# A change to a kernel

A Trainium2 kernel in raw Bass. Each change is traced through the code before it is run; then its result is given, and at the end why.

## The inputs

From the reference program:

~~~python
kernel_name = 'mk_macaron_d1_jaxref_r8_6a0c5b'
_drawn_inputs = setup_inputs
def setup_inputs(seed: int=0):
    np.random.seed(seed)
    _w = jnp.asarray
    def _L0_attn_setup():
        import jax, jax.numpy as jnp
        import numpy as np
        D_MODEL = 128
        NUM_HEADS = 16
        HEAD_DIM = D_MODEL // NUM_HEADS
        key = jax.random.key(seed)
        ks = jax.random.split(key, 9)
        B, S = (2, 256)
        s = 1.0 / np.sqrt(D_MODEL)
        return {'x': jax.random.normal(ks[0], (B, S, D_MODEL), dtype=jnp.float32), 'Wq': jax.random.normal(ks[1], (D_MODEL, D_MODEL), dtype=jnp.float32) * s, 'bq': jnp.zeros((D_MODEL,), dtype=jnp.float32), 'Wk': jax.random.normal(ks[2], (D_MODEL, D_MODEL), dtype=jnp.float32) * s, 'bk': jnp.zeros((D_MODEL,), dtype=jnp.float32), 'Wv': jax.random.normal(ks[3], (D_MODEL, D_MODEL), dtype=jnp.float32) * s, 'bv': jnp.zeros((D_MODEL,), dtype=jnp.float32), 'Wo': jax.random.normal(ks[4], (D_MODEL, D_MODEL), dtype=jnp.float32) * s, 'bo': jnp.zeros((D_MODEL,), dtype=jnp.float32)}
    _L0_attn_in = _L0_attn_setup()
    def _L0_ffn_setup():
        import jax, jax.numpy as jnp
        import numpy as np
        D_MODEL, D_FF, N_EXPERTS, TOP_K = (128, 512, 8, 2)
        BATCH, SEQ = (2, 256)
        key = jax.random.key(seed)
        ks = jax.random.split(key, 10)
        s = 0.02
        return {'x': jax.random.normal(ks[0], (BATCH, SEQ, D_MODEL), jnp.float32), 'Wg': jax.random.normal(ks[1], (D_MODEL, N_EXPERTS), jnp.float32) * s, 'W1': jax.random.normal(ks[2], (N_EXPERTS, D_MODEL, D_FF), jnp.float32) * s, 'b1': jnp.zeros((N_EXPERTS, D_FF), jnp.float32), 'W2': jax.random.normal(ks[3], (N_EXPERTS, D_FF, D_MODEL), jnp.float32) * s, 'b2': jnp.zeros((N_EXPERTS, D_MODEL), jnp.float32), 'Ws1': jax.random.normal(ks[4], (D_MODEL, D_FF), jnp.float32) * s, 'bs1': jnp.zeros((D_FF,), jnp.float32), 'Ws2': jax.random.normal(ks[5], (D_FF, D_MODEL), jnp.float32) * s, 'bs2': jnp.zeros((D_MODEL,), jnp.float32)}
    _L0_ffn_in = _L0_ffn_setup()
    _d = {'L0_attn_x': _L0_attn_in['x'], 'L0_attn_Wq': _L0_attn_in['Wq'], 'L0_attn_bq': _L0_attn_in['bq'], 'L0_attn_Wk': _L0_attn_in['Wk'], 'L0_attn_bk': _L0_attn_in['bk'], 'L0_attn_Wv': _L0_attn_in['Wv'], 'L0_attn_bv': _L0_attn_in['bv'], 'L0_attn_Wo': _L0_attn_in['Wo'], 'L0_attn_bo': _L0_attn_in['bo'], 'L0_ffn_Wg': _L0_ffn_in['Wg'], 'L0_ffn_W1': _L0_ffn_in['W1'], 'L0_ffn_b1': _L0_ffn_in['b1'], 'L0_ffn_W2': _L0_ffn_in['W2'], 'L0_ffn_b2': _L0_ffn_in['b2'], 'L0_ffn_Ws1': _L0_ffn_in['Ws1'], 'L0_ffn_bs1': _L0_ffn_in['bs1'], 'L0_ffn_Ws2': _L0_ffn_in['Ws2'], 'L0_ffn_bs2': _L0_ffn_in['bs2']}
    _x0 = _d['L0_attn_x']
    _d['L0_attn_x'] = jax.random.normal(jax.random.fold_in(jax.random.key(seed), 1), (8, 512, 128), dtype=_x0.dtype)
    del _x0
    return _d
def setup_inputs(seed=0):
    import zlib
    import numpy as np
    out = dict(_drawn_inputs(seed))
    spreads = {'L0_attn_bq': (0.0, 0.724),
     'L0_attn_bk': (0.0, 0.8),
     'L0_attn_bv': (0.0, 0.1),
     'L0_attn_bo': (0.0, 0.1),
     'L0_ffn_b1': (0.0, 0.38),
     'L0_ffn_b2': (0.0, 0.1),
     'L0_ffn_bs1': (0.0, 0.281),
     'L0_ffn_bs2': (0.0, 0.1)}
    factors = {}
    for name, (base, spread) in spreads.items():
        noise = np.random.default_rng([zlib.crc32(name.encode()), seed]).standard_normal(out[name].shape)
        drawn = base * np.exp(spread * noise) if base else spread * noise
        out[name] = jnp.asarray(drawn.astype(out[name].dtype))
    for name, factor in factors.items():
        out[name] = (out[name] * factor).astype(out[name].dtype)
    return out
~~~

## The kernel

This version passes the check below. Parts that the changes do not touch are left out, as marked.

~~~python
from contextlib import ExitStack
import concourse.bass as bass
from concourse import mybir
F32 = mybir.dt.float32
F32R = mybir.dt.float32r
BF16 = mybir.dt.bfloat16
U32 = mybir.dt.uint32
I32 = mybir.dt.int32
ALU = mybir.AluOpType
ACT = mybir.ActivationFunctionType
AX = mybir.AxisListType
P = 128
def wait(eng, sem, value):
    if not isinstance(value, int) or value > 0:
        eng.wait_ge(sem, value)
def exists(k, count):
    return not isinstance(k, int) or 0 <= k < count
# ... lines 18 to 26 left out
def macaron(nc, x_in, Wq, bq, Wk, bk, Wv, bv, Wo, bo, Wg, W1, b1, W2, b2, Ws1, bs1, Ws2, bs2, out):
    BATCH, SEQ, D = x_in.shape
# ... lines 29 to 33 left out
    T = BATCH * SEQ
    NT = T // P
    QT = SEQ // P
    BLK = 512
    SUB = BLK // P
    FC = F // P
    NSH = T // BLK
# ... lines 41 to 47 left out
    R = H // G
# ... lines 49 to 60 left out
    with ctx:
        def sb(name, shape, dt=F32):
            return ctx.enter_context(nc.sbuf_tensor("sb_" + name, shape, dt))
        def sem(name):
            return ctx.enter_context(nc.semaphore(name))
# ... lines 66 to 81 left out
        xn = sb("xn", [P, NT, D])
        bn = sb("bn", [P, 2, 2, QT, 6]); mv = sb("mv", [P, 2, 2, QT, 2])
        vare = sb("vare", [P, 2, QT]); rstd = sb("rstd", [P, 2, 2, QT])
        xT = sb("xT", [P, 2 * NSH, BLK], F32R)
        xT_hi, xT_lo = xT[:, 0:NSH, :], xT[:, NSH:2 * NSH, :]
# ... lines 87 to 100 left out
        x_rows_sb = sb("x_rows", [P, 2, SUB, D])
# ... lines 102 to 107 left out
        yT = sb("yT", [P, 2, BLK]); y_rows = sb("y_rows", [P, 2, SUB, D])
# ... lines 109 to 115 left out
        k_st = xT[:, :, :].rearrange("p (g r) n -> p g r n", r=R)
# ... lines 117 to 123 left out
        ctx_n = sb("ctx_n", [P, QT, D]); ctxT = sb("ctxT", [P, SEQ])
        nmax = sb("nmax", [P, 2, R, QT]); nmax_parts = sb("nmax_parts", [P, 2, R, 2, QT])
        nmaxT = sb("nmaxT", [R * 2 * QT, P], F32R)
        bank = ctx.enter_context(nc.psum_tensor("banks", [P, 8, BLK], F32))
        const_in = sem("const_in"); aside = sem("aside"); x_first = sem("x_first"); x_loaded = sem("x_loaded")
        wg_in = sem("wg_in"); wg_parts = sem("wg_parts")
        pool_const = sem("pool_const"); dve_const = sem("dve_const"); pads_zero = sem("pads_zero")
        out_done = sem("out_done")
        def sems(tag, names):
            return {n: sem(f"{n}_{tag}") for n in names.split()}
        rt, sh, ex = [], [], []
        for f in range(2):
            s = sems(f"route{f}", "stats mv var rstd xn xT_ps xT_hi xT_lo logit_ps logits maths hot count_ps counted "
                                  "rows results gap exp blk filled combined")
            s["picked"] = sem2(f"picked_{f}"); s["scattered"] = sem2(f"scattered_{f}")
            rt.append(s)
            for kind, group in (("shared", sh), ("expert", ex)):
                s = sems(f"{kind}{f}", "h_ps relu h_hi h_lo h_used yT rows_ps rows")
# ... lines 142 to 146 left out
        at = sems("att", "init biased stats mv var rstd xn nmax_parts s_ps s_read st_ps probs pv_ps ctx_raw rden "
                         "nmaxT_ps nmaxT turn_ps turned ctxT_ps ctxT o_ps added v_ps v xT_ps xT q_ps q k_ps k "
                         "qk_z qk_hi")
        kept = sem("kept")
# ... lines 151 to 159 left out
        def pe_turn(pe, s, t, rows, to):
            for j in range(SUB):
                mm = pe.transpose(to[:, j * P:(j + 1) * P], rows[:, j, :], ident[:, :])
            mm.then_inc(s["xT_ps"], 1)
        def pe_turn_all(pe, s, before):
            pe.wait_ge(before["rows"], NEX)
            for t in range(NSH):
                pe.wait_ge(s["xT_lo"], NSH + t - 1)
                pe_turn(pe, s, t, xn[:, SUB * t:SUB * (t + 1), :], bank[:, t % 2, :])
            pe.wait_ge(s["xT_lo"], 2 * NSH)
        def pe_logits(pe, s, o, xT_hi, xT_lo):
            for j in range(SUB):
# ... lines 172 to 184 left out
        def pe_route(pe):
            s = rt[0]
            for t in range(-1, NSH):
                if t + 1 < NSH:
                    pe.wait_ge(s["xn"], SUB * (t + 2))
                    wait(pe, s["xT_lo"], t)
                    pe_turn(pe, s, t + 1, xn[:, SUB * (t + 1):SUB * (t + 2), :], bank[:, (t + 1) % 2, :])
                if t >= 0:
                    pe.wait_ge(s["hot"], t + 1)
                    wait(pe, s["counted"], t)
                    pe_count(pe, s, bank[:, COUNT_BANK, :])
                if t + 1 < NSH:
                    pe.wait_ge(s["xT_lo"], t + 2)
                    wait(pe, s["logits"], t + 1)
                    pe_logits(pe, s, bank[:, LOGIT_BANK, :], xT_hi[:, t + 1, :], xT_lo[:, t + 1, :])
        def pe_blocks(pe, s, count, routed):
# ... lines 201 to 204 left out
            def turn_x(k, par, half):
                pe.wait_ge(s["loaded"][par], 48 * (half + 1))
                wait(pe, s["x_lo"], k)
                for j in range(SUB):
                    mm = pe.transpose(bank[:, T_BANK, j * P:(j + 1) * P], x_rows_sb[:, par, j, :], ident[:, :])
                mm.then_inc(s["x_ps"], 1)
            def hidden(k, par, c):
# ... lines 212 to 216 left out
                else:
                    kk = k if isinstance(k, int) else None
                    at_k = slice(k, k + 1) if kk is not None else bass.ds(k, 1)
# ... lines 220 to 222 left out
                wait(pe, s["h_lo"], FC * (k - 1) + c + 1)
                product(bank[:, H_BANK + c, :], wh, wl, xh, xl, True, True).then_inc(s["h_ps"], 1)
            def output(k, par, c):
# ... lines 226 to 231 left out
                if c == 0:
                    wait(pe, s["yT"], k - 1)
                pe.wait_ge(s["h_lo"], FC * k + c + 1)
                product(bank[:, O_BANK + par, :], wh, wl, h_hi[:, c, :], h_lo[:, c, :],
                        c == 0, c == FC - 1).then_inc(s["h_used"], 1)
            def turn_y(k, par):
                pe.wait_ge(s["yT"], k + 1)
                wait(pe, s["rows"], k)
                for j in range(SUB):
                    mm = pe.transpose(bank[:, Y_BANK, j * P:(j + 1) * P], yT[:, par, j * P:(j + 1) * P], ident[:, :])
                mm.then_inc(s["rows_ps"], 1)
            def body(k, par, half):
                for c in range(FC):
                    if exists(k, count):
                        hidden(k, par, c)
                    if exists(k - 1, count):
                        output(k - 1, 1 - par, c)
                    if c == 1 and routed and exists(k + 1, count):
                        turn_x(k + 1, 1 - par, half + par)
                    if c == 2 and exists(k - 2, count):
# ... lines 252 to 254 left out
            steps(pe, 0, count + 2, 2, count - 2, body)
        def act_turned(act, s, before):
            for t in range(NSH):
                act.wait_ge(s["xT_ps"], before + t + 1)
                act.activation(xT_hi[:, t, :], bank[:, t % 2, :], ACT.Copy).then_inc(s["xT_hi"], 1)
        def act_gates(act, s):
            act.wait_ge(s["counted"], NSH)
            act.activation(gap[:, :], gap[:, :], ACT.Exp).then_inc(s["exp"], 1)
        def act_blocks(act, s, f, count, routed):
            def expert(k):
                at_k = slice(k, k + 1) if isinstance(k, int) else bass.ds(k, 1)
                return act.value_load(blk_e[0:1, at_k], min_val=0, max_val=E - 1)
            def x_hi(k, par):
                act.wait_ge(s["x_ps"], k + 1)
                wait(act, s["h_ps"], FC * (k - 1))
                act.activation(xb_hi[:, par, :], bank[:, T_BANK, :], ACT.Copy).then_inc(s["x_hi"], 1)
            def relu(k, c, e):
                bias = bs1_col[:, c:c + 1] if e is None else b1_col[:, bass.ds(e * FC + c, 1)]
                act.wait_ge(s["h_ps"], FC * k + c + 1)
                act.activation(bank[:, H_BANK + c, :], bank[:, H_BANK + c, :], ACT.Relu, bias=bias)\
                   .then_inc(s["relu"], 1)
            def hi(k, c):
                act.wait_ge(s["relu"], FC * k + c + 1)
                wait(act, s["h_used"], FC * (k - 1) + c + 1)
                act.activation(h_hi[:, c, :], bank[:, H_BANK + c, :], ACT.Copy).then_inc(s["h_hi"], 1)
            def y(k, par):
                e = expert(k) if routed else None
                bias = bs2_col[:, 0:1] if e is None else b2_col[:, bass.ds(e, 1)]
                act.wait_ge(s["h_used"], FC * (k + 1))
                wait(act, s["rows_ps"], k - 1)
                act.activation(yT[:, par, :], bank[:, O_BANK + par, :], ACT.Identity, bias=bias)\
                   .then_inc(s["yT"], 1)
            def body(k, par, half):
                if exists(k, count):
                    e = expert(k) if routed else None
                    for c in range(FC):
                        relu(k, c, e)
                        if c == 1 and routed and exists(k + 1, count):
                            x_hi(k + 1, 1 - par)
                        hi(k, c)
                if exists(k - 1, count):
# ... lines 296 to 299 left out
            steps(act, 0, count + 1, 2, count - 2, body)
        def tile(k, j=0):
            return slice(k + j, k + j + 1) if isinstance(k, int) else bass.ds(k + j, 1)
        def kind(s):
            return 1 if s is at else 0
        def entry(b):
            return slice(b * QT, (b + 1) * QT) if isinstance(b, int) else bass.ds(b * QT, QT)
# ... lines 307 to 311 left out
        def dve_aggregate(dve, s, t, par):
            dve.wait_ge(s["stats"], QT * (t + 1))
            wait(dve, s["xn"], QT * (t - 1))
# ... lines 315 to 317 left out
        def pool_rstd(pool, s, t, par):
            k = kind(s)
            pool.wait_ge(s["mv"], QT * (t + 1))
            wait(pool, s["rstd"], t)
# ... lines 322 to 324 left out
        def dve_norm(dve, s, t, par, to, j):
            k = kind(s)
            if j == 0:
                dve.wait_ge(s["rstd"], t + 1)
            dve.tensor_scalar(to[:, j, :], X[:, tile(t * QT, j), :].rearrange("p o d -> p (o d)"),
                              mv[:, k, par, j, 0:1], rstd[:, k, par, j:j + 1], ALU.subtract, ALU.mult)\
               .then_inc(s["xn"], 1)
# ... lines 332 to 335 left out
        MATHS_ALL = MATHS * NSH
        def dve_top(dve, s, b, o, i):
# ... lines 338 to 341 left out
            elif i == 1:
# ... lines 343 to 346 left out
            elif i == 2:
# ... lines 348 to 351 left out
            elif i == 3:
# ... lines 353 to 355 left out
            elif i == 4:
# ... lines 357 to 360 left out
            elif i == 5:
# ... lines 362 to 364 left out
        def dve_place(dve, s, b, o, i):
# ... lines 366 to 373 left out
            elif i == 1:
# ... lines 375 to 377 left out
            elif i == 2:
                dve.wait_ge(s["maths"], done + 2)
                dve.tensor_reduce(row_f[:, entry(b), :], hot[:, :, :, :], AX.X, ALU.add).then_inc(s["maths"], 1)
            elif i == 3:
                dve.wait_ge(s["maths"], done + 3)
                dve.tensor_copy(row_i[:, entry(b), :], row_f[:, entry(b), :]).then_inc(s["rows"], 1)
        def dve_blocks_of(dve, s):
# ... lines 385 to 390 left out
            dve.wait_ge(s["counted"], NSH)
# ... lines 392 to 403 left out
            dve.tensor_tensor(blk_at[:, :], blk_f[:, :], iota_b[:, :], ALU.add).then_inc(s["blk"], 1)
            then(dve.tensor_tensor(shift[:, :], blocks_upto[:, :], blocks[:, :], ALU.subtract))
            then(dve.tensor_scalar(shift[:, :], shift[:, :], float(BLK), None, ALU.mult))
            then(dve.tensor_tensor(shift[:, :], shift[:, :], region_start[:, :], ALU.subtract))
            then(dve.tensor_tensor(of_expert, wide(iota_e[:, :], 2 * NT, 1),
                                   wide(top_f[:, :, :].rearrange("p t j -> p (t j)"), E, 2), ALU.is_equal))
            then(dve.tensor_tensor(of_expert, of_expert, wide(shift[:, :], 2 * NT, 1), ALU.mult))
            then(dve.tensor_reduce(top_f[:, :, :].rearrange("p t j -> p (t j)"), of_expert, AX.X, ALU.add))
            dve.wait_ge(s["rows"], NSH)
            dve.tensor_tensor(result_i[:, :, :], row_f[:, :, :], top_f[:, :, :], ALU.add).then_inc(s["results"], 1)
        def dve_gates(dve, s):
            dve.wait_ge(s["exp"], 1)
            dve.tensor_scalar(gate[:, 1, :], gap[:, :], 1.0, 2.0, ALU.add, ALU.mult).then_inc(s["gap"], 1)
            dve.wait_ge(s["gap"], 1)
            dve.reciprocal(gate[:, 0, :], gate[:, 1, :]).then_inc(s["gap"], 1)
            dve.wait_ge(s["gap"], 2)
            dve.tensor_tensor(gate[:, 1, :], gate[:, 0, :], gap[:, :], ALU.mult).then_inc(s["gap"], 1)
# ... lines 421 to 431 stand in the diff
                    dve_aggregate(dve, s, t + 2, t % 2)
# ... lines 433 to 441 stand in the diff
                if 0 <= t + 1 < NSH:
                    dve_xT_lo(dve, s, t + 1)
            dve_blocks_of(dve, s)
            dve_gates(dve, s)
        def dve_shared_weights(dve):
            dve.wait_ge(const_in, 16 * LOADS)
            dve.tensor_copy(ws1_hi[:, :, :], ws1_raw.rearrange("d (p c) -> d c p", c=FC)).then_inc(dve_const, 1)
            dve.tensor_copy(ws2_hi[:, :, :].rearrange("p c d -> p (c d)"), ws2_raw).then_inc(dve_const, 1)
            dve.tensor_scalar(bqs_col[:, :], bq_col[:, :], SCALE, None, ALU.mult).then_inc(dve_const, 1)
            dve.wait_ge(dve_const, 8)
            dve.tensor_tensor(ws1_lo[:, :, :], ws1_raw.rearrange("d (p c) -> d c p", c=FC),
                              ws1_hi[:, :, :].bitcast(F32), ALU.subtract).then_inc(dve_const, 1)
            dve.tensor_tensor(ws2_lo[:, :, :].rearrange("p c d -> p (c d)"), ws2_raw,
                              ws2_hi[:, :, :].rearrange("p c d -> p (c d)").bitcast(F32), ALU.subtract)\
               .then_inc(dve_const, 1)
        def dve_xT_lo(dve, s, t, before=0):
            dve.wait_ge(s["xT_hi"], before + t + 1)
            dve.tensor_tensor(xT_lo[:, t, :], bank[:, t % 2, :], xT_hi[:, t, :].bitcast(F32), ALU.subtract)\
               .then_inc(s["xT_lo"], 1)
        def dve_blocks(dve, s, count, routed):
            def w1(k, par, half):
                dve.wait_ge(s["loaded"][par], 48 * (half + 1))
                wait(dve, s["h_ps"], FC * (k - 1))
                dve.tensor_copy(w1_hi[:, par, :, :], w1_raw[:, par, :].rearrange("d (p c) -> d c p", c=FC))\
                   .then_inc(s["w1_hi"], 1)
            def w2(k, par, half):
                dve.wait_ge(s["loaded"][par], 48 * (half + 1))
                wait(dve, s["h_used"], FC * (k - 1))
                dve.tensor_copy(w2_hi[:, par, :, :].rearrange("p c d -> p (c d)"), w2_raw[:, par, :])\
                   .then_inc(s["w2_hi"], 1)
            def x_lo(k, par):
                dve.wait_ge(s["x_hi"], k + 1)
                dve.tensor_tensor(xb_lo[:, par, :], bank[:, T_BANK, :], xb_hi[:, par, :].bitcast(F32), ALU.subtract)\
                   .then_inc(s["x_lo"], 1)
            def h_low(k, c):
                dve.wait_ge(s["h_hi"], FC * k + c + 1)
                dve.tensor_tensor(h_lo[:, c, :], bank[:, H_BANK + c, :], h_hi[:, c, :].bitcast(F32), ALU.subtract)\
                   .then_inc(s["h_lo"], 1)
            def rows(k, par, half):
                dve.wait_ge(s["rows_ps"], k + 1)
                if routed:
                    wait(dve, s["stored"][par], 16 * half)
                    dve.tensor_copy(y_rows[:, par, :, :].rearrange("p s d -> p (s d)"), bank[:, Y_BANK, :])\
                       .then_inc(s["rows"], 1)
                else:
                    at_k = slice(k * SUB, (k + 1) * SUB) if isinstance(k, int) else bass.ds(k * SUB, SUB)
# ... lines 488 to 493 stand in the diff
                        w2(k, par, half)
                    h_low(k, 0)
                    if routed and exists(k + 1, count):
                        w1(k + 1, 1 - par, half + par)
                    h_low(k, 1)
                    if routed and exists(k + 1, count):
                        x_lo(k + 1, 1 - par)
                    h_low(k, 2)
# ... lines 502 to 511 stand in the diff
            steps(dve, 0, count + 2, 2, count - 2, body)
        def dve_combine(dve, s, t, par, half, i):
            e, j = i // QT, i % QT
            if i == 0:
                dve.wait_ge(s["picked"][par], 16 * 2 * QT * (half + 1))
            x = X[:, tile(t * QT, j), :].rearrange("p o d -> p (o d)")
            if e:
                dve.wait_ge(s["combined"], 2 * QT * t + j + 1)
            dve.scalar_tensor_tensor(x, picked[:, par, j, e, :], gate[:, e, tile(t * QT, j)], x,
                                     ALU.mult, ALU.add).then_inc(s["combined"], 1)
            if i == 2 * QT - 1:
                dve.wait_ge(s["combined"], 2 * QT * (t + 1))
        def pool_scatter(pool, f, b, rows):
            s = rt[f]
            if f == 0 and b == 0:
                pool.wait_ge(pads_zero, 16)
            pool.wait_ge(s["rows"], b + 1)
            for t in range(QT):
                for j in range(2):
                    pool.indirect_dma_start(xs, bass.IndirectOffsetOnAxis(ap=row_i[:, QT * b + t, j:j + 1], axis=0),
                                            rows[:, t, :], None).then_inc(s["scattered"][b % 2], 16)
        def pool_route(pool):
            for t in range(-2, NSH + 1):
                if t + 2 < NSH:
                    pool_rstd(pool, rt[0], t + 2, t % 2)
                if t >= 1:
                    pool_scatter(pool, 0, t - 1, xn[:, QT * (t - 1):QT * t, :])
        def pool_weights(pool, s, count):
# ... lines 540 to 548 left out
            def body(k, par, half):
                w2(k, par)
                if exists(k + 1, count):
                    w1(k + 1, 1 - par)
                if s is ex[0] and isinstance(k, int):
                    if k == 0:
                        pool.wait_ge(sh[0]["h_ps"], FC * NSH)
                    g = k if k < 2 else k - count + 4
# ... lines 557 to 563 left out
            steps(pool, 0, count, 2, count - 2, body)
        def pool_gather(pool, f, t):
# ... lines 566 to 570 left out
            wait(pool, s["combined"], 2 * QT * (t - 1))
# ... lines 572 to 576 left out
        def sp_blocks(sp, s, f, count):
            def load(k, par, half):
                at_k = slice(k, k + 1) if isinstance(k, int) else bass.ds(k, 1)
                e = sp.value_load(blk_e[0:1, at_k], min_val=0, max_val=E - 1)
                rows_k = bass.ds(sp.value_load(blk_at[0:1, at_k], min_val=0, max_val=ROWS // BLK - 1) * BLK, BLK)
                wait(sp, s["w1_lo"], k - 1)
                wait(sp, s["w2_lo"], k - 1)
                wait(sp, s["x_ps"], k - 1)
# ... lines 585 to 591 left out
            def store(k, par):
                rows_k = slice(k * BLK, (k + 1) * BLK) if isinstance(k, int) else bass.ds(k * BLK, BLK)
                sp.wait_ge(s["rows"], k + 1)
                alone(sp)
                sp.dma_start(ys[rows_k, :].rearrange("(s p) d -> p s d", p=P), y_rows[:, par, :, :])\
                  .then_inc(s["stored"][par], 16)
            def body(k, par, half):
                if exists(k, count):
                    load(k, par, half)
                if exists(k - 4, count):
                    store(k - 4, par)
            sp.wait_ge(rt[f]["maths"], MATHS_ALL + 2)
            for e in range(E):
                used = sp.value_load(size_i[0:1, e:e + 1], min_val=0, max_val=T)
                sp.dma_start(xs[bass.ds(used + e * REGION, BLK), :], zero_rows).then_inc(rt[f]["filled"], 16)
            sp.wait_ge(rt[f]["blk"], 1)
# ... lines 608 to 615 stand in the diff
        STEPS = G * QT * R
        MISC = {2: ("logit", -2, 0), 36: ("count", -2, 0), 62: ("rT", -1, 0),
                6: ("nmaxT", 0, 1), 10: ("turn", -1, G - 1), 14: ("ctxT", -1, 0), 18: ("o", -1, 0),
                22: ("nmaxT", 0, 2), 26: ("turn", 0, 0), 30: ("v", 1, 0), 34: ("xT", 2, 0),
                38: ("nmaxT", 0, 3), 42: ("turn", 0, 1), 46: ("q", 2, 0), 50: ("k", 2, 0),
                54: ("nmaxT", 1, 0), 58: ("turn", 0, 2)}
        for name, (made, read) in dict(rT=("xT_ps", "xT_lo"), logit=("logit_ps", "logits"),
                                       count=("count_ps", "counted")).items():
            at[name + "_ps"], at[name] = rt[1][made], rt[1][read]
        READ = {"rT": "rT", "logit": "logit", "count": "count", "nmaxT": "nmaxT", "turn": "turned", "ctxT": "ctxT", "o": "added", "v": "v", "xT": "xT", "q": "q", "k": "k"}
        def number(what, b, g):
            return G * b + g + 1 if what in ("nmaxT", "turn") else b + 1
        def present(t, what, db, g):
            return exists(t + db, BATCH)
        def misc_before(t, step):
            keys = sorted(MISC)
            i, u = keys.index(step), t
            while True:
                i -= 1
                if i < 0:
                    i, u = len(keys) - 1, (u - 1 if isinstance(u, int) else t - 1)
                    if isinstance(u, int) and u < FIRST_ROUND:
                        return None
                what, db, g = MISC[keys[i]]
                if present(u, what, db, g):
                    return what, number(what, u + db, g)
# ... lines 642 to 644 left out
        def heads(ap, r, rows):
            return ap[RP * r:RP * r + rows]
        def pe_attention(pe):
            def scores(b, j):
# ... lines 649 to 651 left out
                if j % 2 == 0:
                    wait(pe, at["s_read"], STEPS // 2 * b + j // 2 - 1)
                mm = pe.matmul(bank[:, S_BANK + j % 4, :], q_st[:, g, qt * P:(qt + 1) * P], k_st[:, g, r, :],
# ... lines 655 to 657 left out
            def scores_t(b, s):
# ... lines 659 to 661 left out
                wait(pe, at["probs"], STEPS * b + s - 1)
                pe.matmul(bank[:, ST_BANK + s % 2, :], k_st[:, g, r, kt * P:(kt + 1) * P],
                          q_st[:, g, :], start=True, stop=True).then_inc(at["st_ps"], 1)
            def context(b, par, q):
# ... lines 666 to 669 left out
                if kt == 0:
                    wait(pe, at["ctx_raw"], G * b + g)
                for r in range(R):
                    mm = pe.matmul(heads(bank, r, RP)[:, CTX_BANK, :], v_st[:, par, kt, g * R + r, :],
                                   probs[:, (R * q + r) % RING, :], start=kt == 0, stop=kt == QT - 1)
                mm.then_inc(at["pv_ps"], 1)
            def misc(t, par, step):
                what, db, g = MISC[step]
                b = t + db
                before = misc_before(t, step)
                if before:
                    pe.wait_ge(at[READ[before[0]]], before[1])
                o = bank[:, MISC_BANK, :]
                if what == "rT":
                    pe.wait_ge(rt[1]["xn"], QT * (b + 1))
                    return pe_turn(pe, rt[1], b, xr[:, 1 - par, :, :], o)
                if what == "logit":
                    pe.wait_ge(rt[1]["xT_lo"], b + 1)
                    return pe_logits(pe, rt[1], o, xrT_hi, xrT_lo)
                if what == "count":
                    pe.wait_ge(rt[1]["hot"], b + 1)
                    return pe_count(pe, rt[1], o)
                if what == "nmaxT":
                    pe.wait_ge(at["nmax_parts"], 2 * (G * b + g + 1))
                    mm = pe.transpose(o[0:2 * R * QT, 0:P],
                                      nmax_parts[:, g % 2].rearrange("p r h q -> p (r h q)"), ident[:, :])
                elif what == "turn":
                    pe.wait_ge(at["ctx_raw"], G * b + g + 1)
                    for j in range(QT):
                        mm = pe.transpose(o[:, j * P:(j + 1) * P], ctx_raw[:, j * P:(j + 1) * P], ident[:, :])
                elif what == "ctxT":
                    pe.wait_ge(at["turned"], G * (b + 1))
                    for j in range(QT):
                        mm = pe.transpose(o[:, j * P:(j + 1) * P], ctx_n[:, j, :], ident[:, :])
                elif what == "o":
                    pe.wait_ge(at["ctxT"], b + 1)
                    for j in range(QT):
                        mm = pe.matmul(o[:, j * P:(j + 1) * P], ctxT[:, j * P:(j + 1) * P], wo[:, :],
                                       start=True, stop=True)
                elif what == "v":
                    pe.wait_ge(at["xT"], b + 1)
                    for j in range(QT):
                        mm = pe.matmul(o[:, j * P:(j + 1) * P], xnT[:, j * P:(j + 1) * P], wv[:, :],
                                       start=True, stop=True)
                elif what == "xT":
                    pe.wait_ge(at["xn"], QT * (b + 1))
                    for j in range(QT):
                        mm = pe.transpose(o[:, j * P:(j + 1) * P], xa[:, par, j, :], ident[:, :])
                elif what in ("q", "k"):
                    pe.wait_ge(at["xT"], b + 1)
                    mm = pe.matmul(o, (wq if what == "q" else wk)[:, :], xnT[:, :], start=True, stop=True)
                mm.then_inc(at[what + "_ps"], 1)
            def round_(t, par, half):
                for s in range(STEPS):
# ... lines 724 to 733 left out
                    if s in MISC and present(t, *MISC[s]):
                        misc(t, par, s)
            pe.wait_ge(stack_const, 16 * STACK_CONSTS)
            pe.wait_ge(ex[0]["rows"], NEX)
# ... lines 738 to 741 left out
        def act_attention(act):
            def prob(b, s):
                act.wait_ge(at["st_ps"], STEPS * b + s + 1)
                wait(act, at["pv_ps"], G * QT * b + s // R - 1)
                act.activation(probs[:, s % RING, :], bank[:, ST_BANK + s % 2, :], ACT.Exp).then_inc(at["probs"], 1)
            def context_out(b, g):
                act.wait_ge(at["pv_ps"], QT * (G * b + g + 1))
                wait(act, at["turn_ps"], G * b + g)
                act.activation(ctx_raw[:, :], bank[:, CTX_BANK, :], ACT.Copy).then_inc(at["ctx_raw"], 1)
            def misc(t, par, half, step):
                what, db, g = MISC[step]
                b = t + db
                m = bank[:, MISC_BANK, :]
                act.wait_ge(at[what + "_ps"], number(what, b, g))
                if what == "ctxT":
                    act.activation(ctxT[:, :], m, ACT.Identity, bias=bv_col[:, 0:1]).then_inc(at["ctxT"], 1)
                elif what == "v":
                    v_par = 1 - par
                    act.activation(v_st[:, v_par, :, :, 0:HD].rearrange("p k h d -> p (k h) d"),
                                   m.rearrange("p (kh d) -> p kh d", d=HD), ACT.Copy).then_inc(at["v"], 1)
                elif what == "xT":
                    act.activation(xnT[:, :], m, ACT.Copy).then_inc(at["xT"], 1)
                elif what == "rT":
                    act.activation(xrT_hi, m, ACT.Copy).then_inc(rt[1]["xT_hi"], 1)
                elif what in ("q", "k"):
# ... lines 767 to 772 stand in the diff
            def round_(t, par, half):
                for s in range(STEPS):
                    if s == 4 and exists(t - 1, BATCH):
                        context_out(t - 1, G - 1)
                    if s % (QT * R) == 4 and s > QT * R and exists(t, BATCH):
# ... lines 778 to 785 stand in the diff
            def maxima(b, j):
                g, qt, r = j // (QT * R), j // R % QT, j % R
                dve.wait_ge(at["s_ps"], STEPS // 2 * b + j // 2 + 1)
                slot2 = S_BANK + j % 4 - 1
                dve.tensor_reduce(nmax[:, g % 2, r - 1:r + 1, qt], bank[:, slot2:slot2 + 2, :],
                                  AX.X, ALU.max, negate=True).then_inc(at["s_read"], 1)
            def max_parts(b, g):
                n = G * b + g
                hi, lo = nmax_parts[:, g % 2, :, 0, :], nmax_parts[:, g % 2, :, 1, :]
                dve.wait_ge(at["s_read"], 2 * QT * (n + 1))
                wait(dve, at["nmaxT_ps"], n - 1)
                dve.tensor_copy(hi.bitcast(F32R), nmax[:, g % 2, :, :]).then_inc(at["nmax_parts"], 1)
                dve.wait_ge(at["nmax_parts"], 2 * n + 1)
                dve.tensor_tensor(lo.bitcast(F32R), nmax[:, g % 2, :, :], hi, ALU.subtract)\
                   .then_inc(at["nmax_parts"], 1)
            def misc(t, par, half, step):
                what, db, g = MISC[step]
                b = t + db
                m = bank[:, MISC_BANK, :]
                if what == "rT":
                    dve.wait_ge(rt[1]["xT_hi"], b + 1)
                    dve.tensor_tensor(xrT_lo, m, xrT_hi.bitcast(F32), ALU.subtract).then_inc(rt[1]["xT_lo"], 1)
                elif what == "logit":
                    dve_top(dve, rt[1], b, m, 0)
                elif what == "count":
                    dve_place(dve, rt[1], b, m, 0)
                elif what == "nmaxT":
                    n = G * b + g
                    dve.wait_ge(at["nmaxT_ps"], n + 1)
                    wait(dve, nmax_out, 16 * n)
                    dve.tensor_copy(nmaxT[:, :], m[0:2 * R * QT, 0:P]).then_inc(at["nmaxT"], 1)
                elif what == "turn":
                    n = G * b + g
                    mv4 = m.rearrange("p (q r c) -> p q r c", r=R, c=RP)
                    dve.wait_ge(at["turn_ps"], n + 1)
                    if g == 0:
                        wait(dve, at["ctxT_ps"], b)
                    dve.reciprocal(rden[:, :, :], mv4[:, :, :, HD]).then_inc(at["rden"], 1)
                    dve.wait_ge(at["rden"], n + 1)
                    dve.tensor_tensor(ctx_n[:, :, g * R * HD:(g + 1) * R * HD].rearrange("p q (r d) -> p q r d", d=HD),
                                      mv4[:, :, :, 0:HD],
                                      rden[:, :, :].unsqueeze(3).to_broadcast([P, QT, R, HD]),
                                      ALU.mult).then_inc(at["turned"], 1)
                elif what == "o":
                    dve.wait_ge(at["biased"], b + 1)
                    dve.wait_ge(at["o_ps"], b + 1)
                    at_b = slice(b * QT, (b + 1) * QT) if isinstance(b, int) else bass.ds(b * QT, QT)
                    dve.tensor_tensor(X[:, at_b, :], m.rearrange("p (q d) -> p q d", d=D), X[:, at_b, :],
                                      ALU.add).then_inc(at["added"], 1)
                elif what in ("q", "k"):
                    i = 0 if what == "q" else 1
                    dve.wait_ge(at["qk_hi"], 2 * b + i + 1)
                    dve.tensor_tensor(qk_lo[:, i, :], m, qk_hi[:, i, :].bitcast(F32), ALU.subtract)\
                       .then_inc(at[what], 1)
            def round_(t, par, half):
                for s in range(STEPS):
                    if exists(t + 2, BATCH):
                        if s % 2 and s < 4 * QT:
                            dve_combine(dve, rt[0], t + 2, par, half + 1, s // 2)
# ... lines 845 to 848 left out
                        if 28 <= s < 28 + QT:
                            dve_norm(dve, at, t + 2, par, xa[:, par, :, :], s - 28)
                    if exists(t - 1, BATCH):
# ... lines 852 to 857 left out
                        if 45 <= s < 45 + QT:
                            if s == 45 and exists(t - 3, BATCH):
                                dve.wait_ge(rt[1]["scattered"][1 - par], 16 * 2 * QT * (half - 1 + par))
                                dve.wait_ge(kept, t - 2)
                            dve_norm(dve, rt[1], t - 1, 1 - par, xr[:, 1 - par, :, :], s - 45)
# ... lines 863 to 874 left out
                    if s in MISC and MISC[s][0] in ("nmaxT", "turn", "o", "q", "k", "rT", "logit", "count") and present(t, *MISC[s]):
                        misc(t, par, half, s)
            steps(dve, FIRST_ROUND, ROUNDS, LOOP[0], LOOP[1], round_)
        def pool_attention(pool):
            pool_gather(pool, 0, 0)
            for t in range(FIRST_ROUND, ROUNDS):
                if t > FIRST_ROUND and t + 3 < BATCH:
                    pool_gather(pool, 0, t + 3)
                if t + 2 < BATCH:
                    pool_rstd(pool, at, t + 2, t % 2)
                    x = X[:, QT * (t + 2):QT * (t + 3), :]
                    pool.wait_ge(at["xn"], QT * (t + 3))
# ... lines 887 to 892 left out
                if 0 <= t - 2:
                    pool_scatter(pool, 1, t - 2, xr[:, t % 2, :, :])
                    pool.tensor_copy(xn[:, QT * (t - 2):QT * (t - 1), :], xr[:, t % 2, :, :]).then_inc(kept, 1)
        def sp_attention(sp):
            def stack(b, par, g):
# ... lines 898 to 900 left out
                if not isinstance(b, int) or b > 0:
                    sp.wait_ge(at["st_ps"], STEPS * (b - 1) + QT * R * (g + 1))
                    alone(sp)
                elif g >= 2:
# ... lines 905 to 929 left out
            def round_(t, par, half):
# ... lines 931 to 946 left out
        def _(sp):
# ... lines 948 to 950 left out
            sp.dma_start(X[:, QT:NT, :], x_rows[first:T, :].rearrange("(t p) d -> p t d", p=P)).then_inc(x_loaded, 16)
            column = lambda v: v.rearrange("(p o) -> p o", o=1)
            loads = [(ws1_raw, Ws1), (ws2_raw, Ws2.rearrange("(p c) d -> p (c d)", c=FC)),
                     (bs1_col[:, :], bs1.rearrange("(p c) -> p c", c=FC)), (bs2_col[:, :], column(bs2)),
                     (b1_col[:, :].rearrange("p (e c) -> p e c", c=FC), b1.rearrange("e (p c) -> p e c", c=FC)),
                     (b2_col[:, :], b2.rearrange("e d -> d e")),
                     (wq[:, :], Wq), (wk[:, :], Wk), (wv[:, :], Wv), (wo[:, :], Wo),
                     (bq_col[:, :], column(bq)), (bk_col[:, :], column(bk)), (bv_col[:, :], column(bv)),
                     (bo_rows[:, :], bo.unsqueeze(0).to_broadcast([P, D]))]
            assert len(loads) == LOADS
            for to, of in loads:
                sp.dma_start(to, of, allow_slow_non_contiguous=True).then_inc(const_in, 16)
            sp.wait_ge(dve_const, 1)
            sp.dma_start(xs[PAD:ROWS, :].rearrange("(p s) d -> p s d", p=P),
                         probs[:, 0:4, :].rearrange("p a n -> p (a n)").unsqueeze(1).to_broadcast([P, PAD_BLOCKS * BLK * D // P // 2048, 2048]))\
              .then_inc(pads_zero, 16)
            sp.wait_ge(pads_zero, 16)
            sp_blocks(sp, ex[0], 0, NEX)
            sp_attention(sp)
            sp_blocks(sp, ex[1], 1, NEX)
            for b in range(BATCH):
                sp.wait_ge(rt[1]["combined"], 2 * QT * (b + 1))
                sp.dma_start(out_rows[b * SEQ:(b + 1) * SEQ, :].rearrange("(t p) d -> p t d", p=P),
                             X[:, b * QT:(b + 1) * QT, :]).then_inc(out_done, 16)
            sp.wait_ge(out_done, 16 * BATCH)
        @block.gpsimd
        def _(pool):
            pool.memset(ident[:, :], 0.0).then_inc(pool_const, 1)
            pool.memset(ones_bf[:, :], 1.0).then_inc(pool_const, 1)
            pool.memset(neg_half[:, :], -0.5).then_inc(pool_const, 1)
            pool.iota(iota_e[:, :], [[1, E]], 0, 0, allow_small_or_imprecise_dtypes=True).then_inc(pool_const, 1)
            pool.iota(iota_b[:, :], [[1, NEX]], 0, 0, allow_small_or_imprecise_dtypes=True).then_inc(pool_const, 1)
            pool.wait_ge(pool_const, 5)
            pool.affine_select(out=ident[:, :], in_=ident[:, :], compare_op=ALU.not_equal, fill=1.0,
                               base=0, pattern=[[-1, P]], channel_multiplier=1).then_inc(pool_const, 1)
            pool.affine_select(out=before_bf[:, :], in_=ones_bf[:, :], compare_op=ALU.is_gt, fill=0.0,
                               base=0, pattern=[[1, P]], channel_multiplier=-1).then_inc(pool_const, 1)
            pool_route(pool)
            pool_weights(pool, ex[0], NEX)
            pool_attention(pool)
            pool_weights(pool, ex[1], NEX)
# ... lines 992 to 994 left out
        def _(dve):
            dve.memset(probs[:, 0:4, :], 0.0).then_inc(dve_const, 1)
            dve.memset(probs[:, 4, :], 1.0).then_inc(dve_const, 1)
            dve.memset(scan_one[:, :], 1.0).then_inc(dve_const, 1)
            dve.wait_ge(wg_in, 16)
            dve.tensor_copy(wg_hi[:, :], wg[:, :]).then_inc(wg_parts, 1)
            dve.wait_ge(pool_const, POOL_CONSTS)
            dve.tensor_scalar(region_start[:, :], iota_e[:, :], float(REGION), None, ALU.mult).then_inc(dve_const, 1)
            dve.wait_ge(wg_parts, 1)
            dve.tensor_tensor(wg_lo[:, :], wg[:, :], wg_hi[:, :].bitcast(F32), ALU.subtract).then_inc(wg_parts, 1)
            dve.wait_ge(dve_const, 4)
            dve.tensor_copy(next_row[:, :], region_start[:, :]).then_inc(dve_const, 1)
            dve.wait_ge(dve_const, 5)
            dve.wait_ge(x_first, 16)
            dve_route(dve)
            dve_blocks(dve, sh[0], NSH, False)
            dve_blocks(dve, ex[0], NEX, True)
            dve.tensor_copy(next_row[:, :], region_start[:, :]).then_inc(dve_const, 1)
            dve.wait_ge(dve_const, DVE_CONSTS + 1)
# ... lines 1014 to 1019 stand in the diff
            dve_blocks(dve, sh[1], NSH, False)
        @block.scalar
        def _(act):
            act_turned(act, rt[0], 0)
            act_gates(act, rt[0])
            act.wait_ge(const_in, 16 * LOADS)
            act_blocks(act, sh[0], 0, NSH, False)
            act_blocks(act, ex[0], 0, NEX, True)
            act.wait_ge(dve_const, DVE_CONSTS)
            act.wait_ge(at["init"], G + 2)
            act_attention(act)
            act_gates(act, rt[1])
            act_blocks(act, ex[1], 1, NEX, True)
            act_turned(act, rt[0], NSH)
            act_blocks(act, sh[1], 1, NSH, False)
        @block.tensor
        def _(pe):
# ... lines 1037 to 1039 left out
            pe.wait_ge(rt[0]["counted"], NSH)
            pe.wait_ge(dve_const, DVE_CONSTS)
            pe_blocks(pe, sh[0], NSH, False)
            pe_blocks(pe, ex[0], NEX, True)
            pe_attention(pe)
            pe.wait_ge(rt[1]["counted"], NSH)
            pe_blocks(pe, ex[1], NEX, True)
            pe_turn_all(pe, rt[0], ex[1])
            pe_blocks(pe, sh[1], NSH, False)
# ... lines 1049 to 1070 left out
~~~

## The check

Each version is built for the chip and then run in the instruction-level simulator with its race detector on. The run must end, and the outputs must be finite and agree with the reference within bounds. A version can fail by a data race, a semaphore race, a deadlock, NaN or inf, wrong values, a read of memory that it has not written, or a refusal by the build. The simulator fills memory that was never written with NaN and refuses most reads of bytes that still belong to an earlier tile.

## Change 1, to the kernel above

~~~diff
--- before.py
+++ after.py
@@ -421,11 +421,15 @@
             dve.wait_ge(s["gap"], 3)
         def dve_route(dve):
             s = rt[0]
+            def norm(t):
+                for j in range(QT):
+                    dve_norm(dve, s, t, t % 2, xn[:, SUB * t:SUB * (t + 1), :], j)
             for t in range(-2, NSH + 1):
-                if t == -1:
-                    dve.wait_ge(x_loaded, 16)
                 if t == 2:
                     dve_shared_weights(dve)
+                if t == -1:
+                    norm(0)
+                    dve.wait_ge(x_loaded, 16)
                 if t + 2 < NSH:
                     for j in range(QT):
                         dve_stats(dve, s, t + 2, t % 2, j)
@@ -433,9 +437,8 @@
                 if t >= 1:
                     for i in range(PLACE_STEPS):
                         dve_place(dve, s, t - 1, bank[:, COUNT_BANK, :], i)
-                if 0 <= t + 1 < NSH:
-                    for j in range(QT):
-                        dve_norm(dve, s, t + 1, (t + 1) % 2, xn[:, SUB * (t + 1):SUB * (t + 2), :], j)
+                if 0 <= t and t + 1 < NSH:
+                    norm(t + 1)
                 if 0 <= t < NSH:
                     for i in range(TOP_STEPS):
                         dve_top(dve, s, t, bank[:, LOGIT_BANK, :], i)
@@ -488,6 +491,10 @@
                     xk = X[:, at_k, :]
                     dve.scalar_tensor_tensor(xk, bank[:, Y_BANK, :].rearrange("p (s d) -> p s d", d=D), 0.5, xk,
                                              ALU.mult, ALU.add).then_inc(s["rows"], 1)
+            def combine(k, b, par, half):
+                wait(dve, s["rows"], k - 1)
+                for i in range(2 * QT):
+                    dve_combine(dve, rt[1], b, par, half, i)
             def body(k, par, half):
                 if exists(k, count):
                     if routed:
@@ -502,10 +509,11 @@
                     h_low(k, 3)
                 if exists(k - 2, count):
                     rows(k - 2, par, half - 1)
-                    if s is sh[1]:
-                        dve.wait_ge(s["rows"], k - 1)
-                        for i in range(2 * QT):
-                            dve_combine(dve, rt[1], k - 2, par, half - 1, i)
+                if s is sh[1]:
+                    if not isinstance(k, int) or 1 <= k < count - 1:
+                        combine(k, k - 1, 1 - par, half - 1 + par)
+                    elif k >= count:
+                        combine(k, k - 2, par, half - 1)
             if routed:
                 w1(0, 0, 0)
                 x_lo(0, 0)
@@ -608,8 +616,6 @@
             sp.wait_ge(rt[f]["filled"], 16 * E)
             for p in range(2):
                 sp.wait_ge(rt[f]["scattered"][p], 16 * 2 * NT // 2)
-            if f:
-                sp.wait_ge(kept, NSH)
             steps(sp, 0, count + 4, 4, count, body)
         FIRST_ROUND, ROUNDS = -2, BATCH + 2
         ST_BANK, S_BANK, CTX_BANK, MISC_BANK = 0, 2, 6, 7
@@ -767,6 +773,12 @@
                     i = 0 if what == "q" else 1
                     act.activation(m, m, ACT.Identity, bias=(bqs_col if what == "q" else bk_col)[:, 0:1],
                                    scale=SCALE if what == "q" else 1.0).then_inc(at["qk_z"], 1)
+            def qk_parts(t, step):
+                what, db, g = MISC[step]
+                b = t + db
+                m = bank[:, MISC_BANK, :]
+                if what in ("q", "k"):
+                    i = 0 if what == "q" else 1
                     act.wait_ge(at["qk_z"], 2 * b + i + 1)
                     wait(act, qk_out, 16 * QK_PARTS * b)
                     act.activation(qk_hi[:, i, :], m, ACT.Copy).then_inc(at["qk_hi"], 1)
@@ -778,8 +790,10 @@
                         context_out(t, s // (QT * R) - 1)
                     if exists(t, BATCH):
                         prob(t, s)
-                    if s in MISC and MISC[s][0] in ("ctxT", "v", "xT", "q", "k", "rT") and present(t, *MISC[s]):
-                        misc(t, par, half, s)
+                    if s - 1 in MISC and MISC[s - 1][0] in ("ctxT", "v", "xT", "q", "k", "rT") and present(t, *MISC[s - 1]):
+                        misc(t, par, half, s - 1)
+                    if s - 2 in MISC and present(t, *MISC[s - 2]):
+                        qk_parts(t, s - 2)
             steps(act, FIRST_ROUND, ROUNDS, LOOP[0], LOOP[1], round_)
         TOP_AT, PLACE_AT = (5, 8, 12, 14, 17), (40, 42, 44)
         def dve_attention(dve):
@@ -1014,6 +1028,7 @@
             dve_attention(dve)
             dve_blocks_of(dve, rt[1])
             dve_gates(dve, rt[1])
+            dve.wait_ge(kept, NSH)
             dve_blocks(dve, ex[1], NEX, True)
             for t in range(NSH):
                 dve_xT_lo(dve, rt[0], t, NSH)
~~~

### Trace

1. Hunks in order.
   - Hunk 1 (`dve_route`): `norm(0)` now precedes the `x_loaded` wait and the statistics of block 1. It touches `xn`, `mv`, `rstd`, `X`.
   - Hunk 2: the later norms run only for `0 <= t`.
   - Hunk 3 (`dve_blocks`): a new `combine` helper with a wait on `s["rows"]`.
   - Hunk 4: for `sh[1]`, `dve_combine` moves from block k-2 to block k-1 for most k. It touches `X`, `picked`, `gate`, `rt[1]["combined"]`.
   - Hunk 5 (`sp_blocks`): the `kept` wait is removed.
   - Hunks 6 and 7 (`act_attention`): misc work is issued one step later, and the q/k high part two steps later, on `MISC_BANK`, `qk_hi`.
   - Hunk 8: `dve.wait_ge(kept, NSH)` is placed before `dve_blocks(dve, ex[1], ...)`.

2. Hunk 1, first trips. At t = -2 the statistics of block 0 and `dve_aggregate(dve, s, 0, 0)` are issued. Pool runs `pool_rstd(pool, rt[0], 0, 0)` at its own t = -2. At t = -1, `norm(0)` waits `rstd >= 1` and uses par 0, the same slot.
   Does `norm(0)` read X that has not arrived? `x_first` is waited on before `dve_route`, and the second load is `X[:, QT:NT, :]`, so block 0 comes with the first load. Pool needs only block 0's `mv` to give `rstd` 1, so no cycle arises.

3. Hunk 2. The range t = 0..6 gives `norm(1)`..`norm(7)`; with `norm(0)` all eight blocks are written once. `dve_aggregate` for block 1 waits on `xn` 0, and for block 2 on `xn` 4, already issued earlier on the same queue. `xn` counts still reach 4 per block, as `pe_route` expects (`SUB * (t + 2)`). Nothing is lost here.

4. Hunk 4, indices. Here count = NSH = 4096/512 = 8, and `steps(dve, 0, count + 2, 2, count - 2, body)` has k = 0..9 with static k at the ends.
   - k = 0: neither branch.
   - k = 1 (par 1, half 0): `combine(1, 0, 0, 0)`, block 0, picked slot 0.
   - k = 4 in the loop (par 0, half 2): block 3, par 1, half 1, which is 3 // 2.
   - k = 6: block 5. k = 7: `1 <= 7 < 7` is false and `7 >= 8` is false, so nothing.
   - k = 8: block 6, par 0, half 3. k = 9: block 7, par 1, half 3.
   
   Blocks 0..7 are each combined once, in order, so the `combined` counts inside `dve_combine` (`2 * QT * t + j + 1`) stay in step.

5. Hunk 4, the order on X on VectorE itself. For blocks 0..5, `combine` on block b is at body b+1, and `rows(b)` is at body b+2. `rows` does an in-place `scalar_tensor_tensor(xk, bank[...], 0.5, xk, ...)` on the same X block.
   Does `rows(b)` read X before the combine landed? `dve_combine` ends with `dve.wait_ge(s["combined"], 2 * QT * (t + 1))`, so the same queue waits for its completion first. The VectorE page of the Trainium skill says the drain alone does not make a same-engine read-after-write safe, and here a semaphore does it. For blocks 6 and 7, rows comes first and `wait(dve, s["rows"], k - 1)` asks for 7 and 8, which covers them. Addition commutes, so the final X is the same up to rounding.

6. Hunk 4, other readers of X. Who takes `combined` as the sign that the block is ready? SP does, in its final loop:
   `sp.wait_ge(rt[1]["combined"], 2 * QT * (b + 1))`, then `sp.dma_start(out_rows[b * SEQ:...], X[:, b * QT:(b + 1) * QT, :])`.
   Before the change `rows(k - 2)` was waited on and then combined, so `combined` = 8(b+1) implied that both additions had landed. After it, take b = 0. At body k = 1 VectorE performs eight increments and `combined` reaches 8. SP is released and its DMA reads `X[:, 0:4, :]`. `rows(0)` is issued only at body k = 2, after `rows_ps >= 1`, and writes `X[:, 0:4, :]`.

7. Could anything else order that read after `rows(0)`? SP's preceding work is `sp_blocks(sp, ex[1], 1, NEX)`, whose stores wait on `ex[1]["rows"]` and not on `sh[1]["rows"]`. The output loop contains no wait on `sh[1]["rows"]`. In the other direction, `rows` waits only on `rows_ps` from TensorE, and no engine waits on `out_done` except SP at the end. So the DMA read and the VectorE write of the same SBUF bytes are unordered. The same holds for blocks 1 to 5: at b = 5, `combined` is 48 at body 6 while `rows(5)` comes at body 7. Blocks 6 and 7 are sound. If the store wins, `out` also lacks half of the shared expert's output; the race comes first.

8. Hunks 5 and 8. `kept` is raised by Pool after `tensor_copy(xn..., xr...)`; the last is at t = 9 for block 7, giving 8 = NSH. Pool reaches it after scattering block 7, which needs `rt[1]["rows"]` 8, made during `dve_attention`. VectorE issues those before the new wait, so the wait can be met.
   `xn` is read by `pe_turn_all` only after `ex[1]["rows"] >= NEX`, which follows the new VectorE wait. The definition of `xr` is left out; whether SP's early loads share its bytes, which the old wait would have guarded, cannot be settled from the printed lines.

9. Hunks 6 and 7. MISC's last step is 62 and rT is now done at 63. G, R and STEPS have left-out parts; with 64 steps it fits, and MISC key 62 with dve's use at that step suggests so. For q at 46: scale at 47, `qk_hi` at 48. For k at 50: 51 and 52. `qk_z` is still incremented before the wait on it in the same queue, and the counts `2 * b + i + 1` keep their order.
   Could the delay close a cycle? VectorE at step 46 waits `qk_hi`, so it needs ScalarE through `prob` 48, which needs `st_ps` from TensorE step 48. TensorE's even `scores` wait `s_read` for pairs two back, and VectorE has issued maxima through step 45 or so. The offsets of `scores` and `maxima` are in left-out lines, so a stall there is not shown; with equal offsets the pair needed is already read. TensorE's next misc, at step 50, waits `at["q"]`, which comes after ScalarE's step 48.

10. PSUM in that stretch: `MISC_BANK` gets no TensorE write between 46 and 50, because `misc_before` waits on the read count of the previous item. The bank is handed from ScalarE to VectorE by `qk_hi`, so no new collision appears.

11. Weighing. The fault that follows from printed lines is the release of the output store: `combined` now precedes `rows(b)` for blocks 0 to 5, and the store of `X` is unordered with the in-place add. The semaphore structure leaves this open on every schedule, so the race detector should report it. A stall in attention would come earlier but rests on unseen lines; a possible overlap over `xr` would be the same class. Wrong values are the consequence if the race were not flagged. The forecast is a data race on `X`.

Verdict before the run: it fails with a data race (chance of passing: 4 in 100).

### Result

The version failed with a data race.

~~~text
RaceCondition: Single-core race (core 0)
WRITE(sb_X) without proper synchronization with prior op READ(sb_X) that updates out_done to 16, but this WRITE only waited on out_done >= 0. The prior op is SDMA packets on HWDGE queue of SP (qSPDynamicHW) engines 0,1,2,3,4,5,6,7,8,9,10,11,12,13,14,15 (#533 on engine 0).
Prior Instruction I-1355 :  SP DMACopy wait:S[combined_route1]>=8 out=[dt.float32@out_0_dram_set:[[128, 128], [16384, 4], [1, 128]]] in=[dt.float32@sb_X_set:[[4096, 128], [128, 4], [1, 128]]] queue=qSPDynamicHW mode=Copy oob_is_err=True cce_op=AluOpType.bypass single_packet=False ant_dge_precooked=True  update:S[out_done]+=16
Current Instruction I-5216 : DVE TensorScalarPtr out=[dt.float32@sb_X_set:R[DVE_tmp_5214][[4096, 128], [1, 512]]] in=[dt.float32@banks_set+3584:[[4096, 128], [1, 512]], 0.5, dt.float32@sb_X_set:R[DVE_tmp_5214][[4096, 128], [1, 512]]] op0=AluOpType.mult reverse0=False op1=AluOpType.add reverse1=False apply_transpose=False is_tensor_scalar_addr=False is_scalar_tensor_tensor=True is_tensor_tensor_scan=False negate_second_output=False  update:S[rows_shared1]++1
~~~

## Trying a fix

Step 6 found it: SP's `DMACopy` waits only on `combined_route1` >= 8, while the DVE `TensorScalarPtr` from `banks` with 0.5 is `rows(0)`, issued afterwards. The store must also wait on `sh[1]["rows"]`; this leaves the earlier combines in place.

~~~diff
--- before.py
+++ after.py
@@ -985,4 +985,5 @@
             for b in range(BATCH):
                 sp.wait_ge(rt[1]["combined"], 2 * QT * (b + 1))
+                sp.wait_ge(sh[1]["rows"], b + 1)
                 sp.dma_start(out_rows[b * SEQ:(b + 1) * SEQ, :].rearrange("(t p) d -> p t d", p=P),
                              X[:, b * QT:(b + 1) * QT, :]).then_inc(out_done, 16)
~~~

Each shared block raises `sh[1]["rows"]` once, reaching 8, so every wait can be met. Both additions now precede each store: `rows` covers blocks 0 to 5 and `combined` blocks 6 and 7. TensorE's `turn_y` wait orders successive `rows` increments, so a semaphore race is unlikely. SP has no later work that VectorE needs. What remains is a second fault hidden late in the run; the moved `kept` wait rests partly on left-out lines. Chance of passing: 91 in 100.

The patched version passed the check.

The run confirms that ordering each output store after `rows(b)` as well as after the combine clears the race; it was not run on a chip. The patch cures the fault and gives up no part of the change. For blocks 6 and 7 the new wait orders nothing new, since `combined` already follows `rows` there. The moved `kept` wait and the delayed q/k work passed with it, but no run tested either hunk alone.

## Why change 1 failed

The deciding rule comes from the code: a count on a semaphore covers no work that its engine issues after the counted increments, and here `combined` no longer stood for `rows(b)`.

The passing kernel combined block k-2 after `rows(k - 2)` and `dve.wait_ge(s["rows"], k - 1)`, so one wait implied both additions. A chip could be harmed too: the Trainium skill's overview calls engines independent unless a semaphore orders them, so the store can miss the shared expert's term (not run).

The trace in hindsight. Steps 6 and 7 decided it, and both hold. Step 9 rested on the left-out calls of `scores` and `maxima`, and step 8 on the unseen definition of `xr`. The patched version keeps the moved `kept` wait and the delayed q/k work and passes, so neither doubt becomes a failure in the simulator. The wrong values that steps 7 and 11 name as a consequence were not seen in a run.

To carry over. When one of two in-place additions to a buffer moves ahead of the other, check every consumer that waits on the moved one's semaphore: its count may no longer imply that the other addition is done.
